# A change to a kernel

A Trainium2 kernel in raw Bass. Each change is traced through the code before it is run; then its result is given, and at the end why.

## The inputs

The reference program's inputs, by name, type and shape:

~~~text
x: float32 [128, 64, 128]
adj: float32 [64, 64]
L0_gnn_W1: float32 [128, 128]
L0_gnn_b1: float32 [128]
L0_gnn_W2: float32 [128, 128]
L0_gnn_b2: float32 [128]
L0_ffn_router_w: float32 [8, 128]
L0_ffn_w1: float32 [8, 341, 128]
L0_ffn_w2: float32 [8, 128, 341]
L0_ffn_w3: float32 [8, 341, 128]
L1_gnn_W1: float32 [256, 128]
L1_gnn_b1: float32 [256]
L1_gnn_g1: float32 [256]
L1_gnn_be1: float32 [256]
L1_gnn_W2: float32 [128, 256]
L1_gnn_b2: float32 [128]
L1_gnn_g2: float32 [128]
L1_gnn_be2: float32 [128]
L1_ffn_Wr: float32 [128, 8]
L1_ffn_W1s: float32 [128, 512]
L1_ffn_b1s: float32 [512]
L1_ffn_W2s: float32 [512, 128]
L1_ffn_b2s: float32 [128]
L1_ffn_W1p: float32 [8, 128, 512]
L1_ffn_b1p: float32 [8, 512]
L1_ffn_W2p: float32 [8, 512, 128]
L1_ffn_b2p: float32 [8, 128]
~~~

## The kernel

This version passes the check below. Parts that the changes do not touch are left out, as marked.

~~~python
import numpy as np
import concourse.bass as bass
from concourse import mybir
from contextlib import ExitStack
F32 = mybir.dt.float32
I32 = mybir.dt.int32
U32 = mybir.dt.uint32
ALU = mybir.AluOpType
ACT = mybir.ActivationFunctionType
AX = mybir.AxisListType
N = 64
P = 128
# ... lines 13 to 25 left out
C_ID = 0
C_ONE = C_ID + P
C_LOW = C_ONE + P
C_FLIP = C_LOW + N
# ... lines 30 to 35 left out
C_COLS = C_THR + N
def constants():
    c = np.zeros((P, C_COLS), np.float32)
    i = np.arange(P)
    c[:, C_ID:C_ID + P] = np.eye(P)
    c[:, C_ONE:C_ONE + P] = 1
# ... lines 42 to 60 left out
class Events:
    MADE = dict(
# ... lines 63 to 78 left out
def eig_memory(sb, wide):
    m = {}
    for name, shape in dict(
# ... lines 82 to 90 left out
        X=[N, N], XT=[N, N], R=[N, N], AX=[N, N], LD=[N, N], den=[N, N], num=[N, N], E0=[N, N], mask=[N, N], GR=[N, N], sq2=[N, N], den2=[N, N], inv=[N, N], NEB=[N, N], picks=[N, 2], chosen=[P, MOST],
        W=[N, N], sg=[N, 12], sc=[N, 24], UT2=[N, P],
# ... lines 93 to 105 left out
def tridiagonal_vector(nc, dve, S, E, C, m, ps):
# ... lines 107 to 109 left out
    unit = C[0:N, C_ID:C_ID + N]
# ... lines 111 to 150 left out
def tridiagonal_tensor(nc, pe, S, E, C, m, ps):
# ... lines 152 to 154 left out
    unit = C[0:N, C_ID:C_ID + N]
# ... lines 156 to 169 left out
def tridiagonal_scalar(nc, act, S, E, C, m, ps, t):
# ... lines 171 to 194 left out
def basis_tensor(nc, pe, S, E, C, m, ps):
    T = nc.tensor
    ident, flip = C[0:N, C_ID:C_ID + N], C[0:N, C_FLIP:C_FLIP + N]
# ... lines 198 to 202 left out
    T.transpose(ps[6][0:N, 0:N], m["PAT"], ident).then_inc(S("qb_turned"), 1)
    a, at, b, bt, w, x = m["PA"], m["PAT"], m["PB"], m["PBT"], m["WA"], m["WB"]
    for i in range(LEVELS):
        pe.wait_ge(S("qb_got"), 3 * i + 3)
        T.matmul(ps[5][0:N, 0:N], ident, w, start=True, stop=False)
# ... lines 208 to 213 left out
    T.matmul(ps[5][0:N, 0:N], ident, ident, start=True, stop=False)
# ... lines 215 to 236 left out
def sections_vector(nc, dve, S, E, C, m, ps, t, rest):
# ... lines 238 to 240 left out
    for p, points in enumerate(POINTS):
# ... lines 242 to 248 left out
        places = C[:, C_PT:C_PT + points] if p else C[:, C_GRID:C_GRID + points]
# ... lines 250 to 279 left out
        if p == 0:
            link(V.tensor_tensor(m["CMP"], cnt[0:N, :].unsqueeze(1).to_broadcast([N, N, points]),
                                 C[0:N, C_THR:C_THR + N].unsqueeze(2).to_broadcast([N, N, points]), ALU.is_ge))
# ... lines 283 to 287 left out
        else:
            link(V.tensor_scalar(RC, cnt, C[:, C_J:C_J + 1], None, ALU.is_ge, ALU.add, accum_out=lim[:, 5:6]))
# ... lines 290 to 315 left out
def sections_tensor(nc, pe, S, E, C, m, ps):
    T = nc.tensor
    pair = C[:, C_PAIR:C_PAIR + P]
    SG = m["SG"].rearrange("p (w q) -> p w q", w=4)
    for p, points in enumerate(POINTS):
# ... lines 321 to 330 left out
        if p == 0:
            pe.wait_ge(S("sect_dve"), sect_at(p) + CHAIN + 8)
            T.matmul(ps[3][:, 0:1], m["below"], C[0:N, C_ONE:C_ONE + 1], start=True,
                     stop=True).then_inc(S("sect_grid"), 1)
def eig_vector(nc, dve, S, E, C, m, ps, t, rest):
# ... lines 336 to 339 left out
    ident = C[0:N, C_ID:C_ID + N]
# ... lines 341 to 346 left out
    ch(V.tensor_tensor(m["sq"][:, :], A[:, :], ident, ALU.mult))
# ... lines 348 to 358 left out
    ch(V.tensor_scalar(m["AI"][:, 0:N], ident, m["c"][:, 4:5], None, ALU.mult))
    V.tensor_scalar(m["AI"][:, N:2 * N], ident, m["c"][:, 5:6], None, ALU.mult).then_inc(*E.on("dinv_diag"))
    ch(V.tensor_scalar(m["L"][:, :], ident, dinv[0:N, 0:1], None, ALU.mult))
# ... lines 362 to 373 left out
    ch(V.tensor_tensor(m["Ah"][0:N, :], AT[0:N, :], ident, ALU.add))
    ch(V.tensor_tensor(m["Ah"][N:P, :], AT[N:P, :], C[N:P, C_ID + N:C_ID + P], ALU.add))
# ... lines 376 to 381 left out
    ch(V.tensor_copy(m["AI"][:, 0:N], ident))
# ... lines 383 to 385 left out
    tridiagonal_vector(nc, dve, S, E, C, m, ps)
    SS, AI, F = m["SS"], m["AI"], m["F"]
    dve.wait_ge(S("hh_dve"), STEPS * ND)
    V.tensor_tensor(m["sq"][:, :], AI[:, N:2 * N], ident, ALU.mult).then_inc(*E.on("tri_parts"))
    dve.wait_ge(*E.at("qb_gram"))
    V.scalar_tensor_tensor(out=m["PAT"], in0=ps[7][0:N, 0:N], scalar=-1.0, in1=C[0:N, C_LOW:C_LOW + N], op0=ALU.mult,
# ... lines 392 to 418 left out
    sections_vector(nc, dve, S, E, C, m, ps, t, rest)
# ... lines 420 to 422 left out
    ch(V.tensor_scalar(m["chosen"], C[:, C_PT:C_PT + points], lim[:, 5:6], None, ALU.is_equal))
    ch(V.tensor_scalar(RC[:, 0:points], C[:, C_PT:C_PT + points], lim[:, 5:6], None, ALU.is_equal))
# ... lines 425 to 461 left out
    ch(V.scalar_tensor_tensor(out=g2[:, :], in0=g[:, :], scalar=m["zc"][:, 0:1], in1=C[0:N, C_DOWN:C_DOWN + N],
# ... lines 463 to 477 left out
    W, sc, sg = m["W"], m["sc"], m["sg"]
    cuts, after = slice(15, 48, 16), slice(16, 49, 16)
# ... lines 480 to 488 left out
    R, LD, num, den, zc = m["R"], m["LD"], m["num"], m["den"], m["zc"]
    mask = m["mask"].bitcast(U32)
    grow, srow = ps[7][0:N, 0:N], ps[5][0:N, 0:N]
    for r in range(REFINE):
# ... lines 493 to 495 left out
        V.scalar_tensor_tensor(out=m["sq"][:, :], in0=ident, scalar=1.0, in1=ps[0][0:N, 0:N], op0=ALU.mult, op1=ALU.mult,
                               accum_out=zc[:, 5:6]).then_inc(*E.on(f"gdiag_ready{r}"))
        a = own.inc(V.tensor_tensor(R[:, :], ident, ps[0][0:N, 0:N], ALU.subtract))
# ... lines 499 to 501 left out
        own.inc(V.scalar_tensor_tensor(out=LD[:, :], in0=R[:, :], scalar=0.5, in1=ident, op0=ALU.mult, op1=ALU.add))
        dve.wait_ge(*E.at(f"s_ready{r}"))
        V.scalar_tensor_tensor(out=m["sq2"][:, :], in0=ident, scalar=1.0, in1=ps[2][0:N, 0:N], op0=ALU.mult, op1=ALU.mult,
# ... lines 505 to 510 left out
        ch(V.tensor_tensor(m["AX"][:, :], m["AX"][:, :], ident, ALU.add))
# ... lines 512 to 514 left out
        b = own.inc(V.scalar_tensor_tensor(out=num[:, :], in0=R[:, :], scalar=-1.0, in1=srow, op0=ALU.mult, op1=ALU.mult))
# ... lines 516 to 545 left out
    ch(V.tensor_copy(W[:, :], ps[0][0:N, 0:N]))
    own.inc(V.tensor_tensor(sg[:, 6:9], W[:, cuts], fa, ALU.mult))
    ch(V.tensor_tensor(sc[:, 0:3], W[:, after], sg[:, 0:3], ALU.mult))
    a = own.inc(V.tensor_tensor(sc[:, 0:3], sc[:, 0:3], sg[:, 6:9], ALU.add))
    b = own.inc(V.scalar_tensor_tensor(out=m["sq"][:, 0:N // 2], in0=W[:, 0:N // 2], scalar=1.0, in1=W[:, 0:N // 2],
# ... lines 551 to 569 left out
def eig_tensor(nc, pe, S, E, C, m, ps):
    T = nc.tensor
    ident, ones, flip = C[0:N, C_ID:C_ID + N], C[0:N, C_ONE:C_ONE + P], C[0:N, C_FLIP:C_FLIP + N]
    twice = C[0:N, C_PAIR:C_PAIR + P]
# ... lines 574 to 578 left out
    mm(ps[0][:, 0:P], ones, m["AI"][:, :])
    mm(ps[0][:, P:P + 1], twice, m["c"][:, 5:6]).then_inc(*E.on("dinv_rows"))
    pe.wait_ge(*E.at("lap_ready"))
    T.transpose(ps[1][0:N, 0:N], m["H"][:, :], ident).then_inc(*E.on("lap_turned"))
# ... lines 583 to 586 left out
    tridiagonal_tensor(nc, pe, S, E, C, m, ps)
    pe.wait_ge(*E.at("tri_parts"))
    mm(ps[1][:, 0:N], ones, m["sq"])
    mm(ps[1][:, N:N + STEPS], twice, m["SS"][:, 0:STEPS])
    mm(ps[1][:, N + STEPS:N + STEPS + 1], m["AI"][0:1, N + 1:N + 2].to_broadcast([1, P]), ones[0:1, 0:1]
       ).then_inc(*E.on("tri_rows"))
    basis_tensor(nc, pe, S, E, C, m, ps)
    sections_tensor(nc, pe, S, E, C, m, ps)
    pe.wait_ge(*E.at("pivots_ready"))
    mm(ps[3][0:N, 0:N], C[:, C_ID + N:C_ID + P], m["PVC"][:, :]).then_inc(*E.on("pivots_moved"))
    pe.wait_ge(*E.at("qt_ready"))
    T.transpose(ps[6][0:N, 0:N], m["QT"][:, :], ident)
    pe.wait_ge(*E.at("z_ready"))
    T.transpose(ps[4][0:N, 0:N], m["Z"][:, :], ident).then_inc(*E.on("z_turned"))
# ... lines 601 to 603 left out
    for r in range(REFINE):
# ... lines 605 to 610 left out
        mm(ps[7][0:N, 0:N], ones[:, 0:N], m["sq"][:, :]).then_inc(*E.on(f"grow_ready{r}"))
        pe.wait_ge(*E.at(f"sdiag_ready{r}"))
        mm(ps[5][0:N, 0:N], ones[:, 0:N], m["sq2"][:, :]).then_inc(*E.on(f"srow_ready{r}"))
# ... lines 614 to 618 left out
    pe.wait_ge(*E.at("ut_ready"))
    mm(ps[1][:, 0:N], m["UT2"][:, :], ident).then_inc(*E.on("blocks_ready"))
    mm(ps[2][:, 0:N], twice, m["UT2"][:, 0:N]).then_inc(*E.on("turned_blocks_ready"))
def eig_pool(nc, pool, S, m):
    pool.wait_ge(S("sect_dve"), sect_at(1))
    nc.gpsimd.memset(m["PICK"], 0.0).then_inc(S("sect_blank"), 1)
def eig_scalar(nc, act, S, E, C, m, ps, t):
    act.wait_ge(S("const_in"), 16)
    act.wait_ge(*E.at("deg_ready"))
    act.wait_ge(S("eig_dve"), 1)
    nc.scalar.activation(m["c"][:, 2:4], m["c"][:, 0:2], ACT.Sqrt).then_inc(*E.on("deg_root"))
    tridiagonal_scalar(nc, act, S, E, C, m, ps, t)
    basis_scalar(nc, act, S, E, m, ps)
    sections_scalar(nc, act, S, E, m, t)
    act.wait_ge(*E.at("znorm2"))
    nc.scalar.activation(m["zc"][:, 3:4], m["zc"][:, 2:3], ACT.Sqrt).then_inc(*E.on("znorm"))
    act.wait_ge(*E.at("turned_blocks_ready"))
    nc.scalar.copy(t["UTB"][0:N, 0:N], ps[2][0:N, 0:N]).then_inc(S("ut_half"), 1)
    nc.scalar.copy(t["UTB"][N:P, N:P], ps[2][N:P, 0:N]).then_inc(*E.on("ut_blocks"))
TILES = 16
PAIRS = 4
TOK = PAIRS * P
E8 = 8
HID0 = 341
CH0 = [(0, 128), (128, 128), (256, 85)]
# ... lines 644 to 650 stand in the diff
TOKENS = TILES * TOK
PURE = -(-(TOKENS - E8 * (TS - 1)) // TS)
MIXED = (TOKENS + E8 * (P - 1)) // P - 2 * PURE
MIXED += MIXED % 2
LIST = PURE + MIXED // 2
SETS = PURE + MIXED
NT = 2 * LIST
NS = 2 * SETS
CAP = TOKENS + TS
ROW = P + 4
AT_ID, AT_G2, AT_G1, AT_NEXT = range(P, P + 4)
FULL = P + ROW
NOWHERE = 1 << 20
WB = (2 * HID0 + 3 * P, 2 * CH1 * P + CH1)
WST = (WB[0], WB[1] + P)
WSH = 2 * CH1 * P + CH1 + P
CHUNKS = (3, CH1)
BLOCKS = 20
RING = 8
WAYS = 4
ZERO = E8 * CAP * FULL // (P * BLOCKS)
assert ZERO * P * BLOCKS == E8 * CAP * FULL
K_TRI = 0
K_W8 = K_TRI + P
K_RESET = K_W8 + E8 * GQ
K_CARRY = K_RESET + 2 * E8 * GQ
# ... lines 677 to 687 left out
def route_constants():
# ... lines 689 to 691 left out
    c[:, K_W8:K_W8 + E8 * GQ] = np.repeat(E8 - np.arange(E8), GQ)
    c[:, K_RESET:K_RESET + 2 * E8 * GQ] = np.tile(np.arange(GQ) > 0, 2 * E8)
    e = CAP * np.arange(E8)
    c[0, K_CARRY:K_CARRY + 2 * E8] = np.concatenate([e, 1 - CAP - e])
    c[:, K_BASE:K_BASE + 2 * E8] = np.concatenate([e, 1 - CAP - e])
    c[:, K_START:K_START + 4 * E8] = np.concatenate([e, e, e + CAP - TS, e + CAP - P])
    c[:, K_DOWN] = P - 1 - i
    c[:, K_WHOLE:K_WHOLE + 32] = TS * np.arange(32) + TS - 1
    c[:, K_HALF:K_HALF + 32] = P * np.arange(32)
    c[:, K_J] = i
    c[:, K_FROM:K_FROM + 4 * E8] = i[:, None] - np.repeat([0, PURE, SETS, SETS + PURE], E8)
    c[:, K_SIZE:K_SIZE + 4 * E8] = np.repeat([TS, P, TS, P], E8)
    c[:, K_FIRST:K_FIRST + 2 * E8] = np.arange(2 * E8) % E8 > 0
    c[:, K_OFF:K_OFF + E8] = np.arange(E8)
    return c
SM = {}
def small_layout():
    at = 0
    for name, n in dict(w1g0=P, w2g0=P, b1g0=1, wr0=E8, wr1=E8, w1g1=2 * P, b1g1=2, w2g1=2 * P, b2g1=1, g1=2, be1=2,
                        g2=1, be2=1, b2row=TOK).items():
        SM[name] = (at, at + n)
        at += n
    return at
SMALL = small_layout()
def group(ap):
    return ap.rearrange("p (e q) -> p q e", e=E8)
def by_expert(ap):
    return ap.rearrange("p (e q) -> p e q", q=GQ)
# ... lines 720 to 726 stand in the diff
    return [g] if rest == 0 and 0 <= g < GROUPS else []
class Router:
    def __init__(self, nc, S, K, t, ps, layer):
        self.nc, self.S, self.K, self.t, self.layer = nc, S, K, t, layer
        self.lg, self.rank = ps[5][:, 0:E8 * GQ], ps[7][:, 0:2 * E8 * GQ]
        self.total, self.limit = ps[5][:, 256:256 + 2 * E8], ps[5][:, 272:272 + NS]
    def s(self, name):
        return self.S(f"route_{name}")
    def past(self, name, n):
        return ROUTED[name] * self.layer + n
    def logits(self, pe, tile, xT):
        g = tile // GT
        if tile % GT == 0 and g >= 1:
            pe.wait_ge(self.s("lg_free"), self.past("lg_free", g))
        for q in range(PAIRS):
            at = (tile % GT) * PAIRS + q
            ins = self.nc.tensor.matmul(group(self.lg)[:, at, :], xT[:, q * P:(q + 1) * P],
                                        self.t[f"wr{self.layer}"], start=True, stop=True)
        ins.then_inc(self.s("lg"), 1)
    def choose(self, dve, own, g, beside=lambda k: None):
        V, r, s = self.nc.vector, self.t["rt"], self.s
        lg, c = r["lg"], self.t["rc"]
        w8 = self.K[:, K_W8:K_W8 + E8 * GQ]
        if g >= 1:
            dve.wait_ge(s("rank"), self.past("rank", g))
# ... lines 752 to 790 left out
        n = 2 * E8 * GQ
# ... lines 792 to 796 left out
        V.tensor_tensor(self.t["carry"][:, g + 1, :], self.t["carry"][:, g, :], by_expert(i)[:, :, GQ - 1],
# ... lines 798 to 800 left out
        V.tensor_tensor(by_expert(e), by_expert(e), self.t["carry"][:, g, :].unsqueeze(2).to_broadcast(
            [P, 2 * E8, GQ]), ALU.add).then_inc(s("picked"), 1)
# ... lines 803 to 813 left out
    def count(self, pe, g):
        T, r = self.nc.tensor, self.t["rt"]
        ones = self.t["ones"]
        pe.wait_ge(self.s("picked"), self.past("picked", g + 1))
# ... lines 818 to 820 left out
        T.matmul(self.rank, ones, r["e"], start=False, stop=True).then_inc(self.s("rank"), 1)
    def place(self, dve, own, g):
        V, r, s, c = self.nc.vector, self.t["rt"], self.s, self.t["rc"]
        qs = slice(g * GQ, (g + 1) * GQ)
        dve.wait_ge(s("rank"), self.past("rank", g + 1))
        one = E8 * GQ
# ... lines 827 to 834 left out
    def gates(self, dve, own, g, beside=lambda k: None):
        V, r, s, c = self.nc.vector, self.t["rt"], self.s, self.t["rc"]
        qs = slice(g * GQ, (g + 1) * GQ)
        dve.wait_ge(s("exp"), self.past("exp", (g + 1) * (2 - self.layer)))
        if self.layer == 1:
            V.tensor_scalar(self.t["pay"][:, qs, AT_G1], c["e2"], -0.5, 0.5, ALU.mult, ALU.add).then_inc(s("gates"), 1)
            V.tensor_scalar(self.t["pay"][:, qs, AT_G2], c["e2"], 0.5, 0.5, ALU.mult, ALU.add).then_inc(s("gates"), 1)
            return
        n = own.inc(V.tensor_reduce(c["m1"], group(r["x"]), AX.X, ALU.add))
        beside(0)
        dve.wait_ge(own.sem, n)
        n = own.inc(V.scalar_tensor_tensor(out=c["m2"], in0=c["m1"], scalar=1e-9, in1=c["e2"], op0=ALU.mult,
                                           op1=ALU.add))
        beside(1)
        dve.wait_ge(own.sem, n)
        n = own.inc(V.tensor_scalar(c["mx"], c["m2"], 1.0, None, ALU.add))
        beside(2)
        dve.wait_ge(own.sem, n)
        n = own.inc(V.reciprocal(c["m1"], c["mx"]))
        beside(3)
        dve.wait_ge(own.sem, n)
        own.inc(V.tensor_copy(self.t["pay"][:, qs, AT_G1], c["m1"]))
        own.chain(V.tensor_tensor(self.t["pay"][:, qs, AT_G2], c["m1"], c["e2"], ALU.mult))
        V.nop().then_inc(s("gates"), 1)
    def scatter(self, pool, g, xs, ready):
        pool.wait_ge(self.s("slots"), self.past("slots", 2 * (g + 1)))
        pool.wait_ge(self.s("gates"), self.past("gates", (g + 1) * (1 + self.layer)))
        ready(g)
# ... lines 863 to 870 stand in the diff
            in_=self.t["R"][:, q, :], in_offset=None, bounds_check=E8 * CAP - 1, oob_is_err=False)
    def all_sent(self, eng):
        eng.wait_ge(self.s("sent"), SENT * (self.layer + 1))
    def table(self, dve, own):
        V, K, s, tb = self.nc.vector, self.K, self.s, self.t["tb"]
        count, a, cum = tb["count"], tb["a"], tb["cum"]
        begin, end, u, m, w = (tb[name] for name in ("begin", "end", "u", "m", "w"))
        def by_list(ap):
            return ap.rearrange("p (l e) -> p l e", e=E8)
        def by_kind(ap):
            return ap.rearrange("p (l k e) -> p l k e", l=2, k=2)
        def steps(ap):
            return ap.unsqueeze(1).to_broadcast([P, 2 * E8, 32])
        base, number = K[:, K_BASE:K_BASE + 2 * E8], K[:, K_OFF:K_OFF + E8]
        begins = K[:, K_START:K_START + 4 * E8]
        place, size = K[:, K_FROM:K_FROM + 4 * E8], K[:, K_SIZE:K_SIZE + 4 * E8]
        again = K[:, K_FIRST:K_FIRST + 2 * E8]
        cmp = tb["cmp"].rearrange("p (e i) -> p e i", i=32)
        whole_begin, whole_end = by_kind(begin)[:, :, 0, :], by_kind(end)[:, :, 0, :]
        half_begin, half_end = by_kind(begin)[:, :, 1, :], by_kind(end)[:, :, 1, :]
        dve.wait_ge(s("total"), self.past("total", 1))
        own.chain(V.tensor_tensor(count, self.total, base, ALU.subtract))
        own.chain(V.tensor_tensor(cmp, count.unsqueeze(2).to_broadcast([P, 2 * E8, 32]), steps(K[:, K_WHOLE:K_WHOLE + 32]),
                                  ALU.is_gt))
        own.chain(V.tensor_reduce(a, cmp, AX.X, ALU.add))
# ... lines 896 to 922 left out
        with self.nc.allow_low_precision(reason="whole numbers below 2**24"):
            V.tensor_reduce(self.t["first"], u, AX.X, ALU.add).then_inc(s("first"), 1)
            own.inc(V.tensor_reduce(self.t["expert"], m, AX.X, ALU.add))
        own.chain(V.tensor_reduce(tb["v"], w, AX.X, ALU.add))
        V.tensor_scalar(tb["diag"], self.t["ident"], tb["v"], None, ALU.mult).then_inc(s("limits"), 1)
        own.chain(V.memset(self.t["goal"], NOWHERE))
    def real_rows(self, dve, own):
        V, K, s = self.nc.vector, self.K, self.s
        dve.wait_ge(s("limit_row"), self.past("limit_row", 1))
# ... lines 932 to 935 left out
    def sum_counts(self, pe):
        s = self.s
        pe.wait_ge(s("carried"), self.past("carried", GROUPS))
        self.nc.tensor.matmul(self.total, self.t["ones"], self.t["carry"][:, GROUPS, :], start=True,
                              stop=True).then_inc(s("total"), 1)
    def spread_limits(self, pe):
        s = self.s
        pe.wait_ge(s("limits"), self.past("limits", 1))
        self.nc.tensor.matmul(self.limit, self.t["ones"], self.t["tb"]["diag"][:, 0:NS], start=True,
                              stop=True).then_inc(s("limit_row"), 1)
# ... lines 946 to 1017 left out
def gnn0_pe(nc, pe, S, E, t, ps, route):
    T = nc.tensor
    for s in range(A0_STEPS):
        if s < TILES:
            if s == 0:
# ... lines 1023 to 1025 left out
                T.matmul(ps[6][:, 0:1], t["UTB"], t["ones"][:, 0:1], start=True, stop=True).then_inc(S("a0_rows"), 1)
# ... lines 1027 to 1032 left out
        for g in due(s, GT + 4):
            route.count(pe, g)
# ... lines 1035 to 1042 left out
        if 3 <= s < TILES + 3:
# ... lines 1044 to 1046 left out
            for q in range(PAIRS):
                ins = T.transpose(ps[4][:, q * P:(q + 1) * P], t["pay"][:, (s - 3) * PAIRS + q, 0:P], t["ident"])
# ... lines 1049 to 1059 left out
        if 3 <= s < TILES + 3:
            pe.wait_ge(S("a0_xT"), s - 2)
            route.logits(pe, s - 3, t["xt"][(s - 3) % 2])
def gnn0_act(nc, act, S, t, ps, route):
    A = nc.scalar
    act.wait_ge(S("small_in"), 16)
    for s in range(A0_STEPS):
# ... lines 1067 to 1089 left out
        for g in due(s, GT + 3):
            route.exp(act, g)
def gnn0_dve(nc, dve, own, S, t, ps, route):
# ... lines 1093 to 1095 left out
    for s in range(A0_STEPS):
# ... lines 1097 to 1147 left out
        if due(s, GT + 3):
            route.choose(dve, own, due(s, GT + 3)[0], by_choice)
            moments(3)
            variance()
        else:
            for q in range(PAIRS):
                scaled(q)
            if due(s, GT + 4):
                route.place(dve, own, due(s, GT + 4)[0])
                route.gates(dve, own, due(s, GT + 4)[0], by_gates)
# ... lines 1158 to 1163 left out
                moments(q)
            variance()
def clear_rows(nc, pool, S, zeros, xs):
    nc.gpsimd.memset(zeros, 0.0).then_inc(S("zeros"), 1)
    pool.wait_ge(S("zeros"), 1)
    pool.wait_ge(S("x_in"), 32)
    blocks = xs.rearrange("r c -> (r c)").rearrange("(n p x) -> n p x", p=P, x=ZERO)
    for n in range(BLOCKS):
        pool.dma_start(blocks[n], zeros).then_inc(S("cleared"), 16)
    pool.wait_ge(S("cleared"), 16 * BLOCKS)
def mark_first(nc, pool, S, t, layer):
    step, lane = ((1, N), (P, 1))[layer]
    nc.gpsimd.iota(t["payi"][:, :, AT_ID], pattern=[[step, N]], base=0, channel_multiplier=lane).then_inc(S("ids"), 1)
    pool.wait_ge(S("ids"), layer + 1)
def gnn0_pool(nc, pool, S, t, route, xs):
    mark_first(nc, pool, S, t, 0)
    pool.wait_ge(S("a0_rows_out"), 1)
    pool.wait_ge(S("small_in"), 16)
    nc.gpsimd.tensor_scalar(t["b2mixed"], t["b2row"], t["rows"], None, ALU.mult).then_inc(S("a0_b2"), 1)
    pool.wait_ge(S("a0_b2"), 1)
    pool.wait_ge(S("l1_done"), N)
    for T in range(TILES):
        xt = t["X"][:, T * PAIRS:(T + 1) * PAIRS, :]
        nc.gpsimd.tensor_tensor(xt, xt, pairs(t["b2mixed"]), ALU.add).then_inc(S("a0_pre"), 1)
    def ready(g):
# ... lines 1189 to 1194 stand in the diff
    return j % LIST >= PURE
def sets_of(j):
    k, p = divmod(j, LIST)
    if p < PURE:
        return [SETS * k + p]
    at = SETS * k + PURE + 2 * (p - PURE)
    return [at, at + 1]
def tile_of(n):
    k, i = divmod(n, SETS)
    return LIST * k + (i if i < PURE else PURE + (i - PURE) // 2)
def splits_before(j):
    k, p = divmod(j, LIST)
    return MIXED // 2 * k + max(0, p - PURE)
def loads_to(j):
    return sum(len(sets_of(i)) for i in range(j % RING, j + 1, RING))
def b2_to(j):
    return sets_of(j)[-1] + 1
FIRST_LAYER = dict(w=NS, t=NT, xt=NT, goal=MIXED, ys=NT, up=3 * NT, hs=3 * NT, hh=3 * NT, down=NT)
FIRST_LAYER.update({f"xin{i}": 16 * loads_to(NT - RING + (i - NT) % RING) for i in range(RING)})
FIRST_LAYER.update({f"back{i}": 32 * uses(i, NT) for i in range(RING)})
def experts_sp(nc, sp, S, t, route, xs):
# ... lines 1216 to 1222 stand in the diff
            for r in range(RING):
# ... lines 1224 to 1229 stand in the diff
            for h in range(2):
                sp.dma_start(t["xin"][j % RING][:, h, :], xs[bass.ds(ats[h], P), :]).then_inc(s(f"xin{j % RING}"), 16)
        else:
            sp.dma_start(t["xin"][j % RING], xs[bass.ds(ats[0], TS), :].rearrange("(p h) c -> p h c", h=2)
                         ).then_inc(s(f"xin{j % RING}"), 16)
def experts_pool(nc, pool, S, t, route, xs, result):
    layer = route.layer
    s = lambda n: S(f"tile_{n}")
    past = lambda name, n: FIRST_LAYER[name] * layer + n
    for j in range(NT):
        out, width, column, last = (xs, FULL, P + AT_NEXT, E8 * CAP - 1) if j < LIST else (result, P, P + AT_ID, TOKENS - 1)
        if split(j):
            pool.wait_ge(s("goal"), past("goal", splits_before(j) + 1))
        pool.wait_ge(s("ys"), past("ys", j + 1))
        for h in range(2):
            if split(j):
                k = 2 * splits_before(j) + h
                goal = t["goal"][:, k:k + 1]
            else:
                goal = t["xini"][j % RING][:, h, column:column + 1]
            nc.gpsimd.indirect_dma_start(
                out=out, out_offset=bass.IndirectOffsetOnAxis(ap=goal, axis=0), in_=t["xin"][j % RING][:, h, 0:width],
                in_offset=None, bounds_check=last, oob_is_err=False).then_inc(s(f"back{j % RING}"), 16)
def experts_dve(nc, dve, own, S, t, ps, route):
    layer = route.layer
    s = lambda n: S(f"tile_{n}")
    past = lambda name, n: FIRST_LAYER[name] * layer + n
    V, W = nc.vector, t["W"]
    def weights(j):
        for n in sets_of(j):
# ... lines 1260 to 1266 left out
            V.tensor_copy(t["wst"][n % WAYS][:, 0:WB[layer]], W[:, bass.ds(expert * WB[layer], WB[layer])]).then_inc(s("w"), 1)
# ... lines 1268 to 1301 left out
    route.all_sent(dve)
# ... lines 1303 to 1321 left out
def experts_act(nc, act, S, t, ps, layer):
    s = lambda n: S(f"tile_{n}")
    past = lambda name, n: FIRST_LAYER[name] * layer + n
    A = nc.scalar
    n_c = CHUNKS[layer]
    for j in range(NT):
        for c in range(n_c):
# ... lines 1329 to 1335 left out
            else:
                if j >= 1:
                    act.wait_ge(s("down"), past("down", j))
                bias = [t["wst"][n % WAYS][:, 2 * CH1 * P + c:2 * CH1 * P + c + 1] for n in sets_of(j)]
# ... lines 1340 to 1344 left out
        if layer == 1 and j == LIST - 1:
            for n in range(AHEAD, UNITS):
                shared_act(nc, act, S, t, ps, n)
                if n % (2 * CH1) == 2 * CH1 - 1:
                    keep_shared(nc, act, S, t, ps, n // (2 * CH1))
def experts_pe(nc, pe, S, t, ps, layer):
    s = lambda n: S(f"tile_{n}")
    past = lambda name, n: FIRST_LAYER[name] * layer + n
    T = nc.tensor
    n_c = CHUNKS[layer]
    def turn_in(j):
# ... lines 1356 to 1358 left out
        for h in range(2):
            ins = T.transpose(ps[6][:, h * P:(h + 1) * P], t["xin"][j % RING][:, h, P:2 * P], t["ident"])
# ... lines 1361 to 1377 left out
    def down(j, c):
        n = CH0[c][1] if layer == 0 else P
        at = 2 * HID0 if layer == 0 else CH1 * P
        pe.wait_ge(s("hh"), past("hh", n_c * j + c + 1))
        if c == 0 and j >= 2:
            pe.wait_ge(s("ys"), past("ys", j - 1))
        for h in range(2):
            w = t["wst"][sets_of(j)[h if split(j) else 0] % WAYS]
            ins = T.matmul(ps[4 + j % 2][:, h * P:(h + 1) * P], t["hh"][c][0:n, h * P:(h + 1) * P],
                           w[0:n, at + c * P:at + (c + 1) * P], start=(c == 0 and h == 0),
                           stop=(c == n_c - 1 and h == 1))
        if c == n_c - 1:
            ins.then_inc(s("down"), 1)
    if layer == 1:
        pe.wait_ge(S("a1_xsh"), EARLY)
        pe.wait_ge(S("a1_kept"), TILES - HELD - EARLY)
    turn_in(0)
    for j in range(NT):
        for c in range(n_c):
            up(j, c)
        down(j, 0)
        if j + 1 < NT and j + 1 != LIST:
            turn_in(j + 1)
        for c in range(1, n_c):
            down(j, c)
        if j + 1 == LIST:
            if layer == 1 and HELD:
                pe.wait_ge(s("ys"), past("ys", LIST - 1))
# ... lines 1406 to 1411 stand in the diff
        sp.wait_ge(S(f"tile_back{r}"), 32 * uses(r, NT) * (layer + 1))
    for T in tiles:
        qs = slice(T * PAIRS, (T + 1) * PAIRS)
        sp.dma_start(t["X"][:, qs, :], result[:, qs, :]).then_inc(S(f"rows{layer}_{T}"), 16)
MIX_STEPS = TILES + 4
def mix_dve(nc, dve, own, S, t):
    V = nc.vector
    for s in range(MIX_STEPS):
        if s < TILES:
            dve.wait_ge(S(f"rows0_{s}"), 16)
            norm_sums(V, dve, own, t, t["X"][:, s * PAIRS:(s + 1) * PAIRS, :], S("m_var"))
        if s >= 4:
            T = s - 4
            dve.wait_ge(S("m_hp"), 2 * T + 2)
            for c in range(2):
                V.bn_stats(t["bnh"][:, c, T * 6:(T + 1) * 6], t["HP"][c][:, T * TOK:(T + 1) * TOK]).then_inc(S("bn1_stats"), 1)
        if s < TILES:
            dve.wait_ge(S("m_root"), s + 1)
            if s >= 2:
                dve.wait_ge(S("m_xh"), s - 1)
            n = t["norm"][s % 2]
            own.chain(V.reciprocal(n[:, 0, :], t["sd"][:, 1, :]))
            V.scalar_tensor_tensor(out=n[:, 1, :], in0=t["mv"][:, :, 0], scalar=-1.0, in1=n[:, 0, :], op0=ALU.mult,
                                   op1=ALU.mult).then_inc(S("m_norm"), 1)
            dve.wait_ge(S("m_norm"), s + 1)
def mix_act(nc, act, S, t, ps):
    A = nc.scalar
    for s in range(MIX_STEPS):
# ... lines 1440 to 1448 left out
        if 3 <= s <= TILES + 2:
            T = s - 3
            for c in range(2):
                act.wait_ge(S("m_w1"), 2 * T + c + 1)
                A.activation(t["HP"][c][:, T * TOK:(T + 1) * TOK], ps[2 + 4 * (T % 2) + c][:, :], ACT.Identity,
# ... lines 1454 to 1494 left out
    act.wait_ge(S(f"bn{n}_var"), 1)
    nc.scalar.activation(t["bsd"][:, 2:2 + chunks], t["bsd"][:, 0:chunks], ACT.Sqrt).then_inc(S(f"bn{n}_root"), 1)
def out_act(nc, act, S, t):
    act.wait_ge(S("bn1_ready"), 1)
    for T in range(TILES):
        if T >= 3:
            act.wait_ge(S("o_mm"), T - 2)
        for c in range(2):
            ins = nc.scalar.activation(t["hid"][T % 3][:, c, :], t["HP"][c][:, T * TOK:(T + 1) * TOK], ACT.Relu,
                                       bias=t["bn1"][:, 1, c:c + 1], scale=t["bn1"][:, 0, c:c + 1])
        ins.then_inc(S("o_hid"), 1)
def out_pe(nc, pe, S, t, ps):
    for T in range(TILES):
        pe.wait_ge(S("o_hid"), T + 1)
        if T >= 3:
            pe.wait_ge(S("o_out"), T - 2)
        for c in range(2):
            ins = nc.tensor.matmul(ps[T % 3][:, :], t["w2g1"][:, c * P:(c + 1) * P], t["hid"][T % 3][:, c, :],
                                   start=(c == 0), stop=(c == 1))
        ins.then_inc(S("o_mm"), 1)
def out_dve(nc, dve, S, t, ps):
    V = nc.vector
    for T in range(TILES):
        tk = slice(T * TOK, (T + 1) * TOK)
        dve.wait_ge(S("o_mm"), T + 1)
# ... lines 1520 to 1539 stand in the diff
def unit(n):
    i, k = divmod(n, 2 * CH1)
    return i, k, k in (0, 1, 3, 5), (0, 1, 0, 2, 1, 3, 2, 3)[k]
def bank_free(eng, S, i):
    if i < EARLY:
        eng.wait_ge(S("a1_xsh"), i + 1)
    else:
        eng.wait_ge(S("a1_kept"), i - EARLY + 1)
def shared_pe(nc, pe, S, t, ps, n):
    i, k, rising, c = unit(n)
    if rising:
        n = CH1 * i + c
        if c == 0:
            pe.wait_ge(S("a1_xT"), i + 1)
        if n >= 2:
            pe.wait_ge(S("a1_hh"), n - 1)
        nc.tensor.matmul(ps[2 + c % 2][:, :], t["WS"][:, c * P:(c + 1) * P], t["x1"][i], start=True,
                         stop=True).then_inc(S("a1_up"), 1)
        return
    pe.wait_ge(S("a1_hh"), CH1 * i + c + 1)
    if c == 0 and i >= 2:
        bank_free(pe, S, i - 2)
    for q in range(PAIRS):
        ins = nc.tensor.matmul(ps[4 + 2 * (i % 2)][:, q * P:(q + 1) * P], t["sh"][c][:, q * P:(q + 1) * P],
                               t["WS"][:, (CH1 + c) * P:(CH1 + c + 1) * P], start=(c == 0 and q == 0),
                               stop=(c == CH1 - 1 and q == PAIRS - 1))
    if c == CH1 - 1:
        ins.then_inc(S("a1_down"), 1)
def shared_act(nc, act, S, t, ps, n):
# ... lines 1569 to 1571 left out
    act.wait_ge(S("a1_up"), CH1 * i + c + 1)
    if i >= 1:
        act.wait_ge(S("a1_down"), i)
    nc.scalar.activation(t["sh"][c], ps[2 + c % 2][:, :], ACT.Gelu,
                         bias=t["WS"][:, 2 * CH1 * P + c:2 * CH1 * P + c + 1]).then_inc(S("a1_hh"), 1)
# ... lines 1577 to 1579 left out
def gnn1_pe(nc, pe, S, t, ps, route):
# ... lines 1581 to 1584 left out
    for s in range(A1_STEPS):
        if s < TILES:
# ... lines 1587 to 1589 left out
            for q in range(PAIRS):
                ins = T.transpose(ps[0][:, q * P:(q + 1) * P], t["mgm"][s % 2][:, q * P:(q + 1) * P], t["ident"])
            ins.then_inc(S("a1_t1"), 1)
        for g in due(s, GT + 2):
            route.count(pe, g)
        if s == PLACED:
            route.sum_counts(pe)
        if s == PLACED + 3:
            route.spread_limits(pe)
# ... lines 1599 to 1601 left out
        if 1 <= s <= TILES:
# ... lines 1603 to 1606 left out
            for q in range(PAIRS):
                ins = T.transpose(ps[1][:, q * P:(q + 1) * P], t["pay"][:, i * PAIRS + q, 0:P], t["ident"])
# ... lines 1609 to 1611 left out
        if 1 <= s <= TILES:
            pe.wait_ge(S("a1_xT"), s)
            route.logits(pe, s - 1, t["x1"][s - 1])
        for n in end:
            shared(n)
def gnn1_act(nc, act, S, t, ps, route):
# ... lines 1618 to 1620 left out
    def keep(n):
        i, k, rising, c = unit(n)
        if i >= EARLY and k == 2 * CH1 - 1:
# ... lines 1624 to 1632 left out
    for s in range(A1_STEPS):
# ... lines 1634 to 1642 left out
        for g in due(s, GT + 2):
            route.exp(act, g)
# ... lines 1645 to 1649 left out
    for n in units(A1_STEPS - 1):
        keep(n)
def gnn1_dve(nc, dve, own, S, t, ps, route):
    V, X = nc.vector, t["X"]
    def affine(T):
        if T >= 2:
            dve.wait_ge(S("a1_t1"), T - 1)
        V.tensor_scalar(t["mgm"][T % 2], t["OUT1"][:, T * TOK:(T + 1) * TOK], t["bn2"][:, 0, 0:1], t["bn2"][:, 1, 0:1],
# ... lines 1658 to 1668 left out
    for s in range(A1_STEPS):
# ... lines 1670 to 1680 left out
        for g in due(s, GT + 3):
            route.gates(dve, own, g)
        if due(s, GT + 1):
            route.choose(dve, own, due(s, GT + 1)[0], lambda k: root(s, k + 1))
# ... lines 1685 to 1695 left out
        for g in due(s, GT + 2):
            route.place(dve, own, g)
        for n in units(s - 1):
            i, k, rising, c = unit(n)
            if i < EARLY and k == 2 * CH1 - 1:
                add_shared(i)
        if s == 2:
# ... lines 1703 to 1705 left out
            own.chain(V.tensor_tensor(b2, b2, t["WS"][:, 2 * CH1 * P + CH1:WSH].unsqueeze(1).to_broadcast([P, E8, P]),
                                      ALU.add))
        if s == PLACED + 1:
            route.table(dve, own)
        if s == PLACED + 3:
            route.real_rows(dve, own)
    for n in units(A1_STEPS - 1):
        i, k, rising, c = unit(n)
        if i < EARLY and k == 2 * CH1 - 1:
            add_shared(i)
def gnn1_pool(nc, pool, S, t, route, xs):
    pool.wait_ge(S("bn2_ready"), 1)
    mark_first(nc, pool, S, t, 1)
    def ready(g):
        pool.wait_ge(S("a1_xh"), GT * (g + 1))
        if GT * g < EARLY:
            pool.wait_ge(S("a1_xsh"), GT * (g + 1))
    for g in range(GROUPS):
        route.scatter(pool, g, xs, ready)
LATE = range(EARLY, TILES)
def last_dve(nc, dve, S, t):
    for T in LATE:
        xt = t["X"][:, T * PAIRS:(T + 1) * PAIRS, :]
        dve.wait_ge(S("a1_kept"), T - EARLY + 1)
        dve.wait_ge(S(f"rows1_{T}"), 16)
        nc.vector.tensor_tensor(xt, xt, pairs(t["x1"][T]), ALU.add).then_inc(S("whole"), 1)
def last_store(pool, S, t, out):
    for T in LATE:
        qs = slice(T * PAIRS, (T + 1) * PAIRS)
        pool.wait_ge(S("whole"), T - EARLY + 1)
        pool.dma_start(out[:, qs, :], t["X"][:, qs, :]).then_inc(S("stored"), 16)
    pool.wait_ge(S("stored"), 16 * len(LATE))
def build(nc, d, out, tokens_out, scratch):
    with ExitStack() as ctx:
        def sb(name, shape):
            return ctx.enter_context(nc.sbuf_tensor(name, shape, F32))
        sems = {}
        def S(name):
            if name not in sems:
                sems[name] = ctx.enter_context(nc.semaphore(name))
            return sems[name]
        xs, plane = scratch
        ps = [ctx.enter_context(nc.psum_tensor(f"bank{i}", [P, 512], F32)) for i in range(8)]
        C = sb("consts", [P, C_COLS])
        K = sb("kroute", [P, K_COLS])
        small = sb("small", [P, SMALL])
        R = sb("tokens", [P, N * FULL])
        U1 = sb("u1", [P, TOKENS])
        WIDE = sb("wide", [P, 2 * RING * FULL + 3 * WST[1] + E8 * P])
# ... lines 1755 to 1761 stand in the diff
            t[name] = sb(name, [P, P])[:, :]
        t["X"], t["pay"] = t["R"][:, :, 0:P], t["R"][:, :, P:FULL]
        t["payi"] = R[:, :].bitcast(I32).rearrange("p (q r) -> p q r", r=FULL)[:, :, P:FULL]
        X = t["X"]
        t["mixed"] = WIDE[:, 0:N * (P + 2)].rearrange("p (q r) -> p q r", r=P + 2)
        t["HP"] = [WIDE[:, 0:TOKENS], U1[:, 0:TOKENS]]
        t["OUT1"] = U1[:, :]
        t["WS"] = W[:, E8 * WB[1]:E8 * WB[1] + WSH]
        r = sb("rt", [P, 11 * E8 * GQ])
        t["rt"] = {n: r[:, k * E8 * GQ:(k + 1) * E8 * GQ] for k, n in enumerate(("a", "b", "x", "s", "lg", "o1", "o2"))}
        t["rt"].update({n: r[:, k * E8 * GQ:(k + 2) * E8 * GQ] for n, k in (("o", 5), ("i", 7), ("e", 9))})
        r = sb("rc", [P, 6 * GQ])
        t["rc"] = {n: r[:, k * GQ:(k + 1) * GQ] for k, n in enumerate(("m1", "m2", "mx", "d", "e2", "z"))}
        carry = sb("carry", [P, 4 * (GROUPS + 1) * E8])
        t["idle"] = sb("idle", [P, REST])[:, :]
        slot = ctx.enter_context(nc.sbuf_tensor("slot", [P, 2, N], I32))
        ints = ctx.enter_context(nc.sbuf_tensor("ints", [P, 2, 2], I32))
        goal = ctx.enter_context(nc.sbuf_tensor("goal", [P, 2, 2 * MIXED], I32))
        real = ctx.enter_context(nc.sbuf_tensor("real", [P, 2, 2 * MIXED], U32))
        r = sb("tb", [P, 26 * E8 + P + 1])
        t["tb"] = {n: r[:, 2 * k * E8:2 * (k + 1) * E8] for k, n in enumerate(("count", "a", "cum"))}
        t["tb"].update({n: r[:, (6 + 4 * k) * E8:(10 + 4 * k) * E8] for k, n in enumerate(("begin", "end", "u", "m", "w"))})
        t["tb"]["diag"] = r[:, 26 * E8:26 * E8 + P]
        t["tb"]["v"] = r[:, 26 * E8 + P:26 * E8 + P + 1]
        t["bn"], t["mv"], t["sd"] = sb("bn", [P, PAIRS, 6]), sb("mv", [P, PAIRS, 2]), sb("sd", [P, 3, PAIRS])
# ... lines 1787 to 1797 left out
        t["xin"] = [room(WIDE, 2 * FULL).rearrange("p (h c) -> p h c", h=2) for _ in range(RING)]
        t["xini"] = [a.bitcast(I32) for a in t["xin"]]
        t["wst"] = [room(WIDE, WST[1]) for _ in range(3)]
        t["b2p"] = room(WIDE, E8 * P)
        t["wst"].append(U1[:, 0:WST[1]])
        assert WST[1] <= EARLY * TOK
        at[0] = 0
        t["hh"] = [take(TS) for _ in range(4)]
        at[0] = 2 * TOK + CH1 * TOK
        for name, n in dict(xte=2, hs=3).items():
            t[name] = [take(TS) for _ in range(n)]
        t["yt"] = [a.rearrange("p (h c) -> p h c", h=2) for a in t["hs"][0:2]]
        at[0] = 0
        t["mxh"] = [pairs(take(TOK)) for _ in range(2)]
        t["mga"] = [take(TOK) for _ in range(2)]
        t["hid"] = [work[:, k * 2 * TOK:(k + 1) * 2 * TOK].rearrange("p (c t) -> p c t", c=2) for k in range(3)]
        at[0] = 0
        t["mgm"] = [take(TOK) for _ in range(2)]
        t["sh"] = [take(TOK) for _ in range(CH1)]
        t["x1"] = [U1[:, T * TOK:(T + 1) * TOK] for T in range(TILES)]
        t["tb"]["cmp"] = take(2 * E8 * 32)
        t["b2mixed"], t["rows"] = work[:, 0:TOK], take(1)
        u = [U1[:, k * TOK:(k + 1) * TOK] for k in range(16)]
# ... lines 1821 to 1829 left out
        assert spot[0] <= 13 * TOK, spot
        def layer_view(layer):
            v = dict(t)
            v["carry"] = carry[:, 2 * layer * (GROUPS + 1) * E8:2 * (layer + 1) * (GROUPS + 1) * E8].rearrange("p (g e) -> p g e", e=2 * E8)
            v["slot"] = slot[:, layer, :]
            v["first"], v["expert"] = ints[:, layer, 0:1], ints[:, layer, 1:2]
# ... lines 1836 to 1840 left out
        block = ctx.enter_context(nc.Block())
        @block.sync
        def _(sp):
            sp.dma_start(C[:, :], d["consts"]).then_inc(S("const_in"), 16)
            sp.dma_start(m["A"], d["adj"]).then_inc(S("adj_in"), 16)
            sp.dma_start(m["AT"][0:N, :], d["adjT"]).then_inc(S("adj_in"), 16)
            sp.dma_start(m["AT"][N:P, :], d["adjT"]).then_inc(S("adj_in"), 16)
            for h in range(2):
                sp.dma_start(X[h * N:(h + 1) * N, :, :],
                             d["x"].rearrange("(p two) n d -> two n p d", two=2)[h]).then_inc(S("x_in"), 16)
            sp.dma_start(small[:, :], d["small"]).then_inc(S("small_in"), 16)
            sp.dma_start(K[:, :], d["kroute"]).then_inc(S("kroute_in"), 16)
            sp.dma_start(W[:, 0:E8 * WB[0]], d["w0"]).then_inc(S("w0_in"), 16)
            experts_sp(nc, sp, S, views[0], routes[0], xs)
            fetch_rows(sp, S, t, plane.rearrange("(p q) c -> p q c", p=P), 0, range(TILES))
            sp.wait_ge(S("tile_w"), NS)
            sp.dma_start(W[:, 0:E8 * WB[1]], d["w1"]).then_inc(S("w1_in"), 16)
            sp.dma_start(t["WS"], d["ws"]).then_inc(S("w1_in"), 16)
            sp.wait_ge(S("o_hid"), TILES)
            sp.dma_start(t["b2p"], d["b2p"]).then_inc(S("b2p_in"), 16)
            experts_sp(nc, sp, S, views[1], routes[1], xs)
            fetch_rows(sp, S, t, out, 1, LATE)
        @block.tensor
        def _(pe):
            eig_tensor(nc, pe, S, E, C, m, ps)
            pe.wait_ge(S("kroute_in"), 16)
# ... lines 1867 to 1875 stand in the diff
        def _(dve):
            own = Count(dve, S("dve_own"))
            eig_vector(nc, dve, S, E, C, m, ps, t, own)
            dve.wait_ge(S("small_in"), 16)
            dve.wait_ge(S("kroute_in"), 16)
            for layer in range(2):
                own.chain(nc.vector.tensor_copy(views[layer]["carry"][:, 0, :], K[:, K_CARRY:K_CARRY + 2 * E8]))
            gnn0_dve(nc, dve, own, S, t, ps, routes[0])
            routes[0].table(dve, own)
            routes[0].real_rows(dve, own)
            experts_dve(nc, dve, own, S, views[0], ps, routes[0])
            mix_dve(nc, dve, own, S, t)
            batch_norm_dve(nc, dve, own, S, t, 1, 2, t["bnh"], t["g1"], t["be1"], t["bn1"])
            out_dve(nc, dve, S, t, ps)
            batch_norm_dve(nc, dve, own, S, t, 2, 1, t["bno"], t["g2"], t["be2"], t["bn2"])
            gnn1_dve(nc, dve, own, S, t, ps, routes[1])
            experts_dve(nc, dve, own, S, views[1], ps, routes[1])
            last_dve(nc, dve, S, t)
        @block.scalar
        def _(act):
            eig_scalar(nc, act, S, E, C, m, ps, t)
            gnn0_act(nc, act, S, t, ps, routes[0])
            experts_act(nc, act, S, views[0], ps, 0)
            mix_act(nc, act, S, t, ps)
            batch_norm_act(nc, act, S, t, 1, 2)
            out_act(nc, act, S, t)
# ... lines 1902 to 1905 left out
        def _(pool):
# ... lines 1907 to 1914 left out
def kernel(x, adj, L0_gnn_W1, L0_gnn_b1, L0_gnn_W2, L0_gnn_b2, L0_ffn_router_w, L0_ffn_w1, L0_ffn_w2, L0_ffn_w3,
# ... lines 1916 to 1925 left out
    small = dict(
# ... lines 1927 to 1937 left out
    w1[:, :, 0:CH1 * P] = A(L1_ffn_W1p).transpose(1, 0, 2)
    w1[:, :, CH1 * P:2 * CH1 * P] = A(L1_ffn_W2p).reshape(E8, CH1, P, P).transpose(2, 0, 1, 3).reshape(P, E8, CH1 * P)
    w1[:, :, 2 * CH1 * P:2 * CH1 * P + CH1] = A(L1_ffn_b1p).reshape(E8, CH1, P).transpose(2, 0, 1)
    ws = np.concatenate([A(L1_ffn_W1s), rows(L1_ffn_W2s), column(L1_ffn_b1s, CH1),
                         np.broadcast_to(A(L1_ffn_b2s).reshape(1, P), (P, P))], 1)
    arrays = dict(
# ... lines 1944 to 1951 left out
    xs = nc.dram_tensor("rows", (E8 * CAP, FULL), F32).ap()
# ... lines 1953 to 1956 left out
~~~

## The check

Each version is built for the chip and then run in the instruction-level simulator with its race detector on. The run must end, and the outputs must be finite and agree with the reference within bounds. A version can fail by a data race, a semaphore race, a deadlock, NaN or inf, wrong values, a read of memory that it has not written, or a refusal by the build. The simulator fills memory that was never written with NaN and refuses most reads of bytes that still belong to an earlier tile. The race detector takes semaphore waits and drains, with what follows from them, as order. Queue order serves between TensorE's matmuls and transposes, except in the row-tile case below; on another engine it does not order a compute instruction's write after an earlier compute instruction's read, whatever the distance. It also counts as data races, when nothing orders them, two engines on one PSUM bank and 32-partition quadrant, reads included; two matmuls from different row tiles of one tiling mode into one bank and quadrant; and two Pool instructions in which different Q7 cores both read or both write the same 16 partitions, the cores being counted from each operand's start partition. A wait on an engine's compute instruction covers its earlier compute instructions. Most reads of SBUF or PSUM bytes last written under another tensor's name are refused, padding included.

## Change 1, to the kernel above

~~~diff
--- before.py
+++ after.py
@@ -644,7 +644,7 @@
 CH1 = 4
 EPS = 1e-5
 GQ = 8
-REST = 400
+REST = 200
 GROUPS = N // GQ
 GT = GQ // PAIRS
 TS = 256
@@ -720,7 +720,7 @@
 def per_q(ap):
     return ap.unsqueeze(2).to_broadcast([P, GQ, E8])
 ROUTED = dict(lg=TILES, lg_free=GROUPS, carried=GROUPS, rank=GROUPS, slots=2 * GROUPS, shift=GROUPS, gap=GROUPS, exp=2 * GROUPS,
-              picked=GROUPS, gates=GROUPS, rested=GQ // 2 * GROUPS, total=1, limits=1, limit_row=1, first=1)
+              picked=GROUPS, gates=GROUPS, rested=GQ // 2 * (GROUPS - 1) + 1, total=1, limits=1, limit_row=1, first=1)
 SENT = 16 * N
 def due(s, lag):
     g, rest = divmod(s - lag, GT)
@@ -863,8 +863,14 @@
         for k in range(GQ // 2):
             for q in range(g * GQ + 2 * k, g * GQ + 2 * k + 2):
                 self.send(q, xs).then_inc(self.s("sent"), 16)
+            n = GQ // 2 * g + k
+            if self.layer == 0 and g == GROUPS - 1:
+                if k + 1 < GQ // 2:
+                    continue
+                n = GQ // 2 * g
+            if n or self.layer:
+                pool.wait_ge(self.s("rested"), self.past("rested", n))
             self.nc.gpsimd.memset(self.t["idle"], 0.0).then_inc(self.s("rested"), 1)
-            pool.wait_ge(self.s("rested"), self.past("rested", GQ // 2 * g + k + 1))
     def send(self, q, xs):
         return self.nc.gpsimd.indirect_dma_start(
             out=xs, out_offset=bass.IndirectOffsetOnAxis(ap=self.t["slot"][:, q:q + 1], axis=0),
@@ -1189,6 +1195,9 @@
         pool.wait_ge(S("a0_xh2"), GT * (g + 1))
     for g in range(GROUPS):
         route.scatter(pool, g, xs, ready)
+def keep_warm(nc, t, ps, n):
+    for _ in range(n):
+        nc.tensor.matmul(ps[7][:, :], t["ident"], t["spin"], start=True, stop=True)
 def uses(slot, tiles):
     return len(range(slot, tiles, RING))
 def split(j):
@@ -1216,7 +1225,6 @@
     layer = route.layer
     s = lambda n: S(f"tile_{n}")
     past = lambda name, n: FIRST_LAYER[name] * layer + n
-    route.all_sent(sp)
     sp.wait_ge(S("route_first"), layer + 1)
     for j in range(NT):
         if j == LIST:
@@ -1224,6 +1232,8 @@
                 sp.wait_ge(s(f"back{r}"), past(f"back{r}", 32 * uses(r, LIST)))
         ats = [sp.value_load(t["first"][n:n + 1, 0:1], min_val=0, max_val=E8 * CAP - (P if split(j) else TS))
                for n in sets_of(j)]
+        if j == 0:
+            route.all_sent(sp)
         if j >= RING:
             sp.wait_ge(s(f"back{j % RING}"), past(f"back{j % RING}", 32 * (j // RING)))
         if split(j):
@@ -1406,6 +1416,7 @@
                 for n in range(AHEAD, UNITS):
                     shared_pe(nc, pe, S, t, ps, n)
                 pe.wait_ge(S("a1_kept"), TILES - EARLY)
+            keep_warm(nc, t, ps, 9 if layer == 0 else 1)
             turn_in(LIST)
 def fetch_rows(sp, S, t, result, layer, tiles):
     for r in range(RING):
@@ -1520,20 +1531,15 @@
         V.tensor_scalar(t["OUT1"][:, tk], ps[T % 3][:, :], t["b2g1"], None, ALU.add).then_inc(S("o_out"), 1)
         dve.wait_ge(S("o_out"), T + 1)
         V.bn_stats(t["bno"][:, 0, T * 6:(T + 1) * 6], t["OUT1"][:, tk]).then_inc(S("bn2_stats"), 1)
-FAST = 8
-RATE = 4
+RATE = 6
 EARLY = 4
-RUSH = 2 * CH1 * EARLY // FAST
-HELD = 2
+HELD = 1
 UNITS = 2 * CH1 * TILES
 AHEAD = UNITS - 2 * CH1 * HELD
-A1_STEPS = 2 + RUSH - (FAST * RUSH - AHEAD) // RATE
+A1_STEPS = 2 + -(-AHEAD // RATE)
 PLACED = TILES + 2
-def units_before(s):
-    k = max(0, s - 2)
-    return min(AHEAD, FAST * min(k, RUSH) + RATE * max(0, k - RUSH))
 def units(s):
-    return range(units_before(s), units_before(s + 1))
+    return range(max(0, RATE * (s - 2)), min(AHEAD, max(0, RATE * (s - 1))))
 def thirds(todo):
     n = -(-len(todo) // 3)
     return todo[:n], todo[n:2 * n], todo[2 * n:]
@@ -1755,7 +1761,7 @@
         W = sb("wreg", [P, E8 * WB[1] + WSH])
         assert E8 * WB[0] <= E8 * WB[1] + WSH
         work = sb("work", [P, 4672])
-        t = dict(R=R[:, :].rearrange("p (q r) -> p q r", r=FULL), W=W, ident=C[:, C_ID:C_ID + P], ones=C[:, C_ONE:C_ONE + P])
+        t = dict(spin=C[:, 0:TOK], R=R[:, :].rearrange("p (q r) -> p q r", r=FULL), W=W, ident=C[:, C_ID:C_ID + P], ones=C[:, C_ONE:C_ONE + P])
         for name, (a, b) in SM.items():
             t[name] = small[:, a:b]
         for name in ("UB", "UTB", "AHB"):
@@ -1867,9 +1873,14 @@
             gnn0_pe(nc, pe, S, E, t, ps, routes[0])
             routes[0].sum_counts(pe)
             routes[0].spread_limits(pe)
+            pe.wait_ge(S("route_rested"), GQ // 2 * (GROUPS - 1) + 1)
+            keep_warm(nc, t, ps, 11)
             experts_pe(nc, pe, S, views[0], ps, 0)
+            keep_warm(nc, t, ps, 12)
             mix_pe(nc, pe, S, t, ps)
+            keep_warm(nc, t, ps, 6)
             out_pe(nc, pe, S, t, ps)
+            keep_warm(nc, t, ps, 4)
             gnn1_pe(nc, pe, S, t, ps, routes[1])
             experts_pe(nc, pe, S, views[1], ps, 1)
         @block.vector
~~~

### Trace

1. The diff, hunk by hunk.
 - `REST` goes from 400 to 200: the width of `t["idle"]`.
 - `ROUTED["rested"]` becomes `GQ // 2 * (GROUPS - 1) + 1`: the semaphore `route_rested`.
 - `scatter` waits before the memset of `idle`, and layer 0's last group memsets once.
 - `keep_warm` is new: matmuls of `t["ident"]` with `t["spin"]` into all 512 columns of `ps[7]`.
 - `experts_sp`: `all_sent` moves behind the first `value_load`.
 - `experts_pe`: a `keep_warm` of 9 or 1 stands before `turn_in(LIST)`.
 - `RATE`, `HELD`, `A1_STEPS` and `units` are altered; `FAST`, `RUSH` and `units_before` go.
 - `t["spin"]` is `C[:, 0:TOK]`.
 - The tensor block gains a wait on `route_rested` and `keep_warm` of 11, 12, 6 and 4.

2. The `rested` counts. GQ = 8 and GROUPS = 64/8 = 8. In layer 0, g = 0..6 gives n = 0..27: n = 0 has no wait, n = 1 waits for 1, n = 27 waits for 27, and each trip adds one, so 28 stand. At g = 7, k = 0..2 continue; k = 3 sets n = 28, waits for 28 and adds one: 29. The constant is 4·7 + 1 = 29. Layer 1 starts with `past("rested", 0)` = 29 and ends with a wait for 29 + 31 = 60 before the last memset. Each memset waits for all earlier ones, so the rewrites of `idle` are ordered. Any other wait on `rested` in printed code is the new PE wait for 29, which only Pool's increments can meet. The counts agree.

3. Can the PE wait for 29 block Pool's progress? Pool's scatter of group 7 needs `slots`, `gates` and `a0_xh2`, from `gnn0_dve` and its partners. PE has issued `gnn0_pe` by then, with every `route.count`, and also the sums. Nothing printed in layer 0's scatter depends on `experts_pe`. No cycle.

4. Moved `all_sent` in `experts_sp`. The `value_load` reads `t["first"]`, covered by `sp.wait_ge(S("route_first"), layer + 1)`. The first DMA out of `xs` comes after `if j == 0: route.all_sent(sp)`, in the same trip. Every later load follows it on SP. The sent total is unchanged at 16 · 64 per layer, since both `send` calls still run before the `continue`.

5. Schedule of the shared units. UNITS = 128, AHEAD = 120, A1_STEPS = 2 + 20 = 22. `units(2)` is 0..5, `units(10)` is 48..53, and `units(21)` is 114..119; units(s) is empty below 2. All 120 are covered once. PLACED = 18, so `spread_limits` and `real_rows` at step 21 still fall inside the loop. GT = 2, and place for g = 7 is at 14 + 4 = 18, gates at 19.

6. Do bank waits stall in that schedule? Unit 7 ends tile 0 at step 3, and DVE adds it at step 4; PE asks for `a1_xsh` 1 at unit 18, step 5. Tile 3 ends with unit 31 at step 7, added at step 8; tile 5 needs it at unit 42, step 9. Tile 6 asks for `a1_kept` 1 at unit 50, step 10, and tile 4 ends with unit 39 at step 8. Input is no tighter: tile i is turned near step i + 1 and used from step 2 + 8i/6. The held tile is 15; `TILES - HELD - EARLY` = 11 matches tiles 4..14 kept. These hold, with `keep`'s body left out.

7. Operand check of `keep_warm`. `spin` reads 512 columns of `C`; the printed offsets give 128 + 128 + 64 + 64 = 384 up to the end of `C_FLIP`, and more constants, the 128-wide pair among them, follow before `C_COLS`. All of `C` arrives by one DMA that engines wait for. Output is 512 fp32, one 2 KiB bank, which is the limit. Legal.

8. The 11 before layer 0's experts: who still reads `ps[7]`? `rank` is `ps[7][:, 0:2 * E8 * GQ]`. Pool's 29th increment follows `pool.wait_ge(self.s("slots"), self.past("slots", 2 * (g + 1)))` for g = 7, which comes from `place`, the reader of `rank`. Totals and limits lie in `ps[5]`. Ordered.

9. The 9 or 1 before `turn_in(LIST)`, and the 12 after the experts. PE has just passed `pe.wait_ge(s("hh"), past("hh", n_c * j + c + 1))` for the last chunk of j, so the up results feeding it have been evacuated, whichever banks the left-out `up` uses. Only the down banks `ps[4 + j % 2]` are outstanding. In layer 1 the shared products go to banks 2, 3, 4 and 6. Bank 7 is clear.

10. The 6 after `mix_pe`: who reads `ps[7]` at the end of the mix? `mix_act` has `A.activation(t["HP"][c][:, T * TOK:(T + 1) * TOK], ps[2 + 4 * (T % 2) + c][:, :], ACT.Identity,`. For T = 0 that is banks 2 and 3; for T = 7, banks 6 and 7; for the last tile T = 15 and c = 1 it is 2 + 4 + 1 = bank 7, all 512 columns. ACT reads it after `act.wait_ge(S("m_w1"), 2 * T + c + 1)`, that is 32, an increment which PE's matmul gives.

11. What holds PE between that matmul and `keep_warm(nc, t, ps, 6)`? The block prints only `mix_pe(...)` and then `keep_warm`, whose body has no wait. A wait that guards reuse inside `mix_pe` would concern tile 13's read before tile 15 is written; it cannot cover tile 15's own read, which depends on tile 15's matmul. Only a trailing wait on `m_hp` 32 would. The body of `mix_pe` is left out; before this change nothing after it needed such a wait, because `out_pe` begins with `pe.wait_ge(S("o_hid"), T + 1)`, and `o_hid` follows `bn1_ready`, behind all the mix's reads.

12. The consequence. PE issues six full-bank writes to bank 7 directly behind the final product, while ACT's activation is just released. The Trainium skill on PSUM says two engines in the same bank and quadrant at once raise a collision, and that the hardware does not arbitrate. The writes also use `start=True`, so tile 15's product would be replaced by columns of `C`; the unordered pair is met before that value reaches the output.

13. The 4 after `out_pe`: the outputs there are `ps[T % 3]`, banks 0 to 2, and the passed `o_hid` waits order the mix's reads of bank 7. This place is clean.

14. Weighing. Semaphore counts, unit schedule and the other warm-up places close on printed lines. The write of `ps[7]` after `mix_pe` against ACT's read for T = 15, c = 1 has no printed order. The remaining doubt is an unseen trailing wait in `mix_pe`. The forecast is a data race on bank 7.

Verdict before the run: it fails with a data race (chance of passing: 14 in 100).

### Result

The version failed with a data race.

~~~text
PsumBankConflict: PSUM bank conflict (core 0): Activation READ(bank7) and the earlier PE WRITE(bank7) both use PSUM bank 7, partitions 0-31, and nothing orders them: the earlier instruction is PE instruction #2118 and engine Activation is only synchronized with PE instructions through #2112.
Prior Instruction I-6256 :  PE Matmult out=[dt.float32@bank7_set:[[512, 128], [1, 512]]] in=[dt.float32@consts_set:[[685, 128], [1, 512]], dt.float32@consts_set:[[685, 128], [1, 128]]] start_tensor_calc=True stop_tensor_calc=True tile_size=(128, 128) tile_position=(0, 0) 
Current Instruction I-23147 : ACT Activation wait:S[m_w1]>=32 out=[dt.float32@u1_set+7680:[[8192, 128], [1, 512]]] in=[dt.float32@bank7_set:[[512, 128], [1, 512]], dt.float32@small_set+530:[[1306, 128], [1, 1]], 1, 0] func=ActivationFunctionType.Identity  update:S[m_hp]++1
~~~

## Trying a fix

Steps 10 to 12 found it: ACT's read after `m_wl`-free order, `S[m_w1]>=32`, is T = 15, c = 1; PE #2118 is the sixth matmul of `keep_warm(nc, t, ps, 6)`, past #2112. A wait for `m_hp` 32 before that call must order them.

~~~diff
--- before.py
+++ after.py
@@ -1879,4 +1879,5 @@
             keep_warm(nc, t, ps, 12)
             mix_pe(nc, pe, S, t, ps)
+            pe.wait_ge(S("m_hp"), 2 * TILES)
             keep_warm(nc, t, ps, 6)
             out_pe(nc, pe, S, t, ps)
~~~

`m_hp` rises once per activation, two per tile, so 32 follows the last read of bank 7 and the six writes come after it. The final activations wait for `m_w1`, already issued by PE, and not for `out_pe`, so no cycle arises. The other warm-up places follow waits covering bank 7's readers. The remaining risk is a later fault in layer 1, where the new unit schedule meets left-out lines. Chance of passing: 83 in 100.

The patched version passed the check.

The pass confirms that a PE wait for the mix's last read orders the pair (the patched version was not run on a chip). It cures the fault and keeps the change, giving up any overlap of the six matmuls with the mix's remaining activations. The call could instead stand behind `out_pe`'s first `o_hid` wait.

The cause's phrase "read after `m_wl`-free order" is wrong: the semaphore is `m_w1`, and the read does wait for it. The forecast's words on the other warm-up places rest partly on left-out lines.

## Why change 1 failed

The rule is the check's, and the PSUM page of the Trainium skill states it too: two engines on one bank and quadrant must be ordered, reads included. `m_w1` orders the activation behind PE's product; it does not order PE's later writes behind the activation. Before the change PE's next matmul stood in `out_pe`, behind `o_hid`.

A chip could give wrong results too: the page reports a collision error with wrong reads, and a warm-up write that lands before the read overwrites tile 15's product even without an overlap in time.

The trace in hindsight. The forecast was right, and by the right cause. Steps 10 and 11 decided it.

The open doubt of step 11, an unseen trailing wait in the left-out body of `mix_pe`, is settled by the message: nothing orders the pair. That step's "Only a trailing wait on `m_hp` 32 would" is too narrow: a PE wait for `bn1_ready` or `o_hid`, both behind the mix's reads, would serve as well.

Steps 6, 8 and 9 rested partly on left-out lines of `keep`, `place` and `up`, so step 14's words that the unit schedule and the other warm-up places "close on printed lines" are too strong. The failing run got past the wait for 29, the 11, the 9 and the 12, and its message names none of these. The 4 and the 1 come after the fault; the patched version keeps both and passed, as it did with the new unit schedule. That supports the other hunks as a whole, though no run tested one alone.

To carry over. When matmuls are added to a kernel, dummy ones included, find each other engine's last earlier access, read or write, to the banks and quadrants they write. Check that PE's waits, directly or through what follows from them, put the matmuls behind that access; that the access waited for PE is not enough.
